# A change to a kernel

A Trainium2 kernel in Tile. Each change is traced through the code before it is run; then its result is given, and at the end why.

## The kernel

This version passes the check below. Parts that the changes do not touch are left out, as marked.

~~~python
import math
PLAN = {'wq': [[7, 'T1', 0, 'P'], [7, 'T1', 1, 'P'], [10, 'T2', 0, 'P'], [10, 'T2', 1, 'P'], [14, 'T1', 2, 'V'],
        [14, 'T1', 3, 'V'], [15, 'T2', 2, 'P'], [16, 'T2', 3, 'P'], [17, 'T3', 0, 'P'], [17, 'T3', 1, 'P'],
        [18, 'T4', 0, 'P'], [18, 'T4', 1, 'P'], [19, 'T3', 2, 'P'], [19, 'T3', 3, 'P'], [20, 'T4', 2, 'P'],
        [20, 'T4', 3, 'P']],
 'wo': [[4, 5, 1, 'P'], [4, 5, 0, 'P'], [5, 4, 1, 'P'], [12, 3, 1, 'V'], [9, 4, 3, 'P'], [7, 5, 2, 'P'],
        [10, 6, 2, 'P'], [8, 5, 3, 'P'], [11, 6, 1, 'P'], [13, 3, 0, 'P'], [14, 3, 3, 'P'], [12, 3, 2, 'P'],
        [5, 4, 0, 'P'], [11, 6, 0, 'P'], [9, 4, 2, 'P'], [12, 6, 3, 'P']],
 'keeps': [[8, 'B11', 0], [12, 'B11', 1], [13, 'B21', 0], [14, 'B21', 1], [11, 'T1', 0], [16, 'T1', 1],
           [19, 'T3', 0], [21, 'T3', 1]],
 'scaled': [[40, 1, 'A'], [49, 2, 'A'], [6, 0, 'A'], [40, 2, 'A'], [22, 0, 'A'], [55, 3, 'A'], [25, 3, 'A'],
            [3, 3, 'A'], [39, 0, 'A'], [22, 2, 'A'], [38, 3, 'A'], [62, 2, 'A'], [62, 0, 'A'], [54, 3, 'A'],
            [53, 0, 'A'], [60, 3, 'A'], [11, 2, 'A'], [55, 2, 'A'], [57, 0, 'A'], [12, 3, 'A'],
            [56, 3, 'A'], [39, 3, 'A'], [56, 2, 'A'], [13, 3, 'A'], [15, 0, 'A'], [21, 2, 'A'],
            [13, 2, 'A'], [4, 3, 'A'], [45, 2, 'A'], [49, 3, 'A'], [4, 2, 'A'], [6, 2, 'A'], [50, 0, 'A'],
            [6, 3, 'A'], [23, 3, 'A'], [31, 2, 'A'], [15, 2, 'A'], [41, 2, 'A'], [35, 2, 'A'], [2, 3, 'A'],
            [48, 2, 'A'], [36, 2, 'A'], [14, 2, 'A'], [17, 2, 'A'], [29, 3, 'A'], [7, 3, 'A'], [9, 2, 'A'],
            [17, 0, 'A'], [46, 3, 'A'], [57, 1, 'A'], [16, 3, 'A'], [45, 3, 'A']],
 'folds': 'PPPPPPPP',
 'b2': {'loads': [0, 1],
        'stats': [2, 3],
        'norms': [2, 3],
        'trans': [4, 4],
        'moves': [4, 4, 4, 4, 5, 5, 5, 5, 5, 5, 6, 6, 6, 6, 6, 6]},
 'b3': {'loads': [4, 5],
        'stats': [6, 7],
        'norms': [7, 7],
        'trans': [8, 8],
        'moves': [8, 8, 8, 8, 9, 9, 9, 9, 9, 9, 10, 10, 10, 10, 10, 10]},
 'norm2': 'PA',
 'norm3': 'AA',
 'SPLIT': 2,
 'rings': {'B11': [-10, -8], 'B21': [-9, -7], 'T1': [-6, -4], 'T3': [-1, 2]},
 'pslots': [list(range(-6, 8)), [-7, -6, -5, -4, -3, -2, -1, 0, 2, 3, 4, 5, 6, 7]],
 'xsums': [{'S1': -4, 'S2': -3, 'S4': -2, 'S3': 2}, {'S1': -5, 'S2': -4, 'S4': -3, 'S3': 1}],
 'foldat': [1, 1, 3, 3, 4, 5, 6, 7],
 'st0': [0, 0, 0, 0, 7, 1, 0, 0, 0, 0, 4, 1, 0, 3, 2, 0, 0, 0, 0, 2, 0, 0, 4, 3, 0, 1, 0],
 'stg': [0, 0, 0, 0, 5, 1, 0, 2, 3, 0, 1, 1, 0, 3, 0, 0, 0, 2, 0, 2, 2, 0, 2, 2, 0, 2, 0],
 'even': {'loads': [-22, -21],
          'stats': [-20, -19],
          'norms': [-18, -17],
          'trans': [-17, -16],
          'moves': [-13, -13, -13, -13, -13, -13, -13, -13, -12, -12, -12, -12, -12, -12, -12, -12]},
 'odd': {'loads': [-15, -14],
         'stats': [-13, -12],
         'norms': [-12, -11],
         'trans': [-10, -10],
         'moves': [-9, -9, -9, -9, -9, -9, -8, -8, -8, -8, -8, -8, -7, -7, -7, -7]},
 'aside': [0, 2, 3, 4, 5],
 'woload': [[0, 0, 3], [3, 0, -1], [3, 1, 1], [2, 0, 2], [2, 1, 2], [0, 1, 0]],
# ... lines 51 to 124 left out
AF = mybir.ActivationFunctionType
ALU = mybir.AluOpType
P = 128
HEADS = 32
LN_EPS = 1e-5
MASKED = 3.0e38
NO_SCORE = 1.0e38
# ... lines 132 to 143 left out
):
    nc = tc.nc
    B, S, D = x.shape
    T = mask.shape[2]
    HD = D // HEADS
    NC = D // P
    NQ = NC
    NH = P // HD
    NS = S // P
    NT = T // P
    NO = D // 512
    K = 32
    NA = P // K
    NI = T // (2 * K)
    assert NH == 4 and NS == 2 and NT == 2 and S == 256 and T == 256 and NA == 4
    NEG_SCALE = -1.0 / math.sqrt(HD)
    N = B * NQ
    const = ctx.enter_context(tc.tile_pool(name="const", bufs=1))
    xp = ctx.enter_context(tc.tile_pool(name="xp", bufs=2))
    rp = ctx.enter_context(tc.tile_pool(name="rp", bufs=PLAN.get('bufs',{}).get('rp',4)))
    lnp = ctx.enter_context(tc.tile_pool(name="lnp", bufs=2))
    kp = ctx.enter_context(tc.tile_pool(name="kp", bufs=2))
    vp = ctx.enter_context(tc.tile_pool(name="vp", bufs=PLAN.get('bufs',{}).get('vp',2)))
    atp = ctx.enter_context(tc.tile_pool(name="atp", bufs=3))
    ep = ctx.enter_context(tc.tile_pool(name="ep", bufs=PLAN.get('bufs',{}).get('ep',4)))
    ptp = ctx.enter_context(tc.tile_pool(name="ptp", bufs=PLAN.get('bufs',{}).get('ptp',3)))
    asp = ctx.enter_context(tc.tile_pool(name="asp", bufs=PLAN.get('bufs',{}).get('asp',3)))
    up = ctx.enter_context(tc.tile_pool(name="up", bufs=1))
    sm = ctx.enter_context(tc.tile_pool(name="sm", bufs=8))
    dram = ctx.enter_context(tc.tile_pool(name="dram", bufs=1, space=bass.MemoryType.DRAM))
    PS = bass.MemoryType.PSUM
    ps_s = ctx.enter_context(tc.tile_pool(name="ps_s", bufs=4, space=PS))
    ps_v = ctx.enter_context(tc.tile_pool(name="ps_v", bufs=2, space=PS))
    ps_q = ctx.enter_context(tc.tile_pool(name="ps_q", bufs=1, space=PS))
    ps_o = ctx.enter_context(tc.tile_pool(name="ps_o", bufs=1, space=PS))
    NK = D // P // 2
    ring = const.tile([P, NK, NK, P], F32, tag="ring", name="ring")
    ident = ring[:, 0, 0, :]
    make_identity(nc, ident)
    mhalf = const.tile([P, NS], F32, tag="mhalf", name="mhalf")
    nc.gpsimd.memset(mhalf, -0.5)
    ctx.enter_context(tc.manual_schedule())
    busy = ps_s.tile([P, P], F32, tag="sc", name="busy")
# ... lines 187 to 189 left out
    QP = PLAN.get('qp', {})
    at_end = []
    in_loop = []
    def issue(key, to, of):
        mode = QP.get(key, 0)
        if mode == 2 and key[0] == 'r' and key[:2] != 'ri':
            mode = 1
        if mode == 0 or not in_loop:
            nc.sync.dma_start(to, of)
        elif mode == 1:
            nc.gpsimd.dma_start(to, of)
        else:
            at_end.append(partial(nc.gpsimd.dma_start, to, of))
    def per(n):
        return f"{n}" if n < 24 or n >= 56 else f"%{n % 8}"
    def pb(b, first=4):
        return f"{b}_" if b < first or b == B - 1 else ""
    def load_x(b, s, h=None):
        if b not in xs:
            xs[b] = xp.tile([P, NS, D], F32, tag="x", name=f"x_{b}")
        cols = ds(0, D) if h is None else ts(h, 512)
        issue(f'x{pb(b)}{s}{h}', xs[b][:, s, cols], x[b, ts(s, P), cols])
    def load_k(n):
        b, g = divmod(n, NQ)
        ks[n] = kp.tile([P, 2, T], F32, tag="k", name=f"k_{n}")
        issue(
            f'k{per(n)}', ks[n], kv[b, g // 2, :, : 2 * T].rearrange("p (g t) -> p g t", g=2)
        )
    VSPLIT = PLAN.get('vsplit', 0)
    loaded, read = set(), set()
    VTAIL = PLAN.get('vtail', 0)
    VO = PLAN.get('vo', (0, 1, 2, 3))
    if VSPLIT:
        v_all = vp.tile([P, 2, NI, P], F32, tag="v", name="v_all")
    def load_v(n):
        b, g = divmod(n, NQ)
        assert n not in loaded, ('twice', n)
        if VSPLIT and not (VTAIL and n >= VTAIL):
            held = [m for m in loaded if m not in read and not (VTAIL and m >= VTAIL)]
            assert all(n < VSPLIT and m % 2 != n % 2 for m in held), (n, held)
        loaded.add(n)
        if n >= VSPLIT:
            loaded.add(n + 1)
        if VTAIL and n >= VTAIL:
            vs[n] = wq[:, VO[(n - VTAIL) // 2]].rearrange("p (g i) v -> p g i v", g=2)
        elif VSPLIT:
            vs[n - n % 2] = v_all
        else:
            vs[n] = vp.tile([P, 2, NI, P], F32, tag="v", name=f"v_{n}")
        of = kv[b, g // 2, :, 2 * T :].rearrange("p (g i v) -> p g i v", g=2, i=NI)
        if n < VSPLIT:
            issue(f'v{per(n)}', v_all[:, n % 2], of[:, n % 2])
        else:
            issue(f'v{per(n)}', vs[n], of)
    def load_res(b, s, h):
        rs[b, s, h] = rp.tile([P, 512], F32, tag="r", name=f"r_{b}_{s}_{h}")
        issue(f'r{pb(b, 2)}{s}{h}', rs[b, s, h], x[b, ts(s, P), ts(h, 512)])
    gam = const.tile([P, NC], F32, tag="gam", name="gam")
    bet = const.tile([P, NC], F32, tag="bet", name="bet")
    gs = const.tile([P, NC], F32, tag="gs", name="gs")
    turn = gs[:, :NK]
    qa = const.tile([P, NQ, S + 1], F32, tag="qa", name="qa")
    wq = const.tile([P, NC, NC, P], F32, tag="wq", name="wq")
    qlo = const.tile([P, NK, S], F32, tag="qlo", name="qlo")
    qhi = ring[:, 0:2].rearrange("p o (e c) q -> p (o e) (c q)", e=2)
    kept = {
        name: dram.tile([P, NK, NK * P], F32, tag=name, name=f"kept_{name}")
        for name in ("T1", "T3", "B11", "B21")
    }
    wo = const.tile([P, 7, NK, 512], F32, tag="wo", name="wo")
    B11, B21, B22, T1, T2, T3, T4 = range(7)
    B12 = T1
    def load_wq(o):
        nc.sync.dma_start(wq[:, o], wq_[o])
    def load_wo(which, pair):
        k, h = {B11: (0, 0), B21: (1, 0), B12: (0, 1), B22: (1, 1)}[which]
        rows = woT[ds((NK * k + 2 * pair) * P, 2 * P), ts(h, 512)]
        issue(
            f'wo{which}{pair}', wo[:, which, ts(pair, 2)], rows.rearrange("(c p) q -> p c q", c=2)
        )
    def sum_wo(which, c, engine=nc.gpsimd):
        a, b, op = {
            T3: (B22, B12, ALU.subtract), T2: (T3, B11, ALU.add),
            T4: (B21, T2, ALU.subtract), T1: (B12, B11, ALU.subtract),
        }[which]
        engine.tensor_tensor(wo[:, which, c], wo[:, a, c], wo[:, b, c], op)
    mks = {}
    def load_mask(b):
        mk = sm.tile([P, 2, T], U8, tag="mk", name=f"mk_{b}", bufs=1)
        nc.sync.dma_start(mk, mask[:, b : b + 2].to_broadcast([P, 2, T]))
        mks[b], mks[b + 1] = mk[:, 0], mk[:, 1]
# ... lines 281 to 299 left out
    WO_LOADS = PLAN.get('woload', [[B12, 0, -1], [B22, 0, -1], [B11, 0, -1], [B12, 1, -1], [B22, 1, -1], [B11, 1, -1]])
    for which, pair, slot in WO_LOADS:
# ... lines 302 to 305 left out
    def ln_stats(b, s, parts=range(3), later=None):
        if s == 0 and 0 in parts:
            mvs[b] = sm.tile([P, NS, 2], F32, tag="mv", name=f"mv_{b}", bufs=2)
            rstds[b] = sm.tile([P, NS], F32, tag="rstd", name=f"rstd_{b}", bufs=2)
        if 0 in parts:
            sts[b, s] = sm.tile([P, 2, 6], F32, tag="st", name=f"st_{b}_{s}", bufs=2)
        for h in range(2):
            if h in parts:
                nc.vector.bn_stats(sts[b, s][:, h, :], xs[b][:, s, ts(h, 512)])
        if 2 not in parts:
            return
        nc.vector.bn_aggr(mvs[b][:, s, :], sts[b, s].rearrange("p h k -> p (h k)"))
        ve = sm.tile([P, 1], F32, tag="ve", name=f"ve_{b}_{s}", bufs=2)
        nc.vector.tensor_scalar(ve, mvs[b][:, s, 1:2], LN_EPS, None, ALU.add)
        def pow_():
            nc.gpsimd.tensor_tensor(rstds[b][:, s : s + 1], ve, mhalf[:, :1], ALU.pow)
        if later is None:
            pow_()
        else:
            later.append(pow_)
    def ln_norm(b, s, engine):
        if engine is nc.scalar:
            shift = sm.tile([P, 1], F32, tag="shift", name=f"shift_{b}_{s}", bufs=2)
            nc.gpsimd.tensor_scalar(
                shift, mvs[b][:, s, 0:1], rstds[b][:, s : s + 1], -1.0, ALU.mult, ALU.mult
            )
            engine.activation(
                xs[b][:, s, :], xs[b][:, s, :], AF.Identity,
                bias=shift, scale=rstds[b][:, s : s + 1],
            )
            return
        engine.tensor_scalar(
            xs[b][:, s, :], xs[b][:, s, :], mvs[b][:, s, 0:1], rstds[b][:, s : s + 1],
            ALU.subtract, ALU.mult,
        )
    xnT0 = lnp.tile([P, NC, S + 1], F32, tag="xnT", name="xnT_0")
    xnTs[0] = lambda c: xnT0[:, c, :]
    px0 = {}
    def transpose_x0(s):
        for g in range(2):
            px0[s, g] = ps_v.tile([P, NC // 2, P], F32, tag="pv", name=f"px0_{s}_{g}")
            for i in range(NC // 2):
                nc.tensor.transpose(
                    px0[s, g][:, i, :], xs[0][:, s, ts(NC // 2 * g + i, P)], ident
                )
    def copy_x0(s, c, engine):
        to, pt = xnT0[:, c, ts(s, P)], px0[s, c // (NC // 2)][:, c % (NC // 2), :]
        g, b = gam[:, c : c + 1], bet[:, c : c + 1]
        if engine is nc.scalar:
            nc.scalar.activation(to, pt, AF.Identity, bias=b, scale=g)
        else:
            nc.vector.tensor_scalar(to, pt, g, b, ALU.mult, ALU.add)
    def first_q(s, chunks=range(NC)):
        if s == 0:
            pqs[0] = ps_q.tile([P, 512], F32, tag="pq", name="pq_0")
        cols = ds(0, P) if s == 0 else ds(P, P + 1)
        for c in chunks:
            nc.tensor.matmul(
                pqs[0][:, cols], wq[:, 0, c, :], xnT0[:, c, cols],
                start=(c == chunks[0]), stop=(c == chunks[-1]),
            )
        nc.scalar.activation(qa[:, 0, cols], pqs[0][:, cols], AF.Copy, scale=NEG_SCALE)
    xes, px1 = {}, {}
    def transpose_x1(p):
        if p == 0:
            tile_ = lnp.tile([P, NC * (S + 1)], F32, tag="xnT", name="xnT_1")
            px1["to"] = tile_[:, : NC * S].rearrange("p (c t) -> p c t", c=NC)
            xnTs[1] = lambda c: px1["to"][:, c, :]
        pt = px1[p] = ps_v.tile([P, 2, S], F32, tag="pv", name=f"px1_{p}")
        for i in range(2):
            for s in range(NS):
                nc.tensor.transpose(pt[:, i, ts(s, P)], xs[1][:, s, ts(2 * p + i, P)], ident)
    def copy_x1(p):
        nc.scalar.copy(px1["to"][:, ts(p, 2), :], px1.pop(p))
    def blocks_x(b, s):
        if s == 0:
            xes[b] = xp.tile([P, NA, NC, NS, K], F32, tag="x", name=f"xe_{b}")
        nc.vector.transpose(
            xes[b][:, :, :, s, :],
            xs[b][:, s, :].rearrange("p (c q k) -> p q c k", c=NC, q=NA),
        )
    def move_x(b, part):
        if 0 in part:
            tile_ = lnp.tile([P, NC * (S + 1)], F32, tag="xnT", name=f"xnT_{b}")
            xnT = tile_[:, : NC * S].rearrange(
                "p (a c s k) -> p a c s k", a=NA, c=NC, s=NS
            )
            to_move[b] = xnT
            xnTs[b] = lambda c: xnT[:, :, c, :, :]
        for i in part:
            a, q = i % NA, (i + i // NA) % NA
            issue(f'mv{pb(b)}{i}', to_move[b][ts(q, K), a], xes[b][ts(a, K), q])
    to_move, pqs = {}, {}
    def make_q(n, second=False, chunks=range(NC)):
        b, o = divmod(n, NQ)
        if chunks[0] == 0:
            if second:
                bank = ps_o.tile([P, 512], F32, tag="po", name=f"pq_{n}")
            else:
                bank = ps_q.tile([P, 512], F32, tag="pq", name=f"pq_{n}")
            pqs[n] = bank[:, : S + 1] if b == 0 else bank[:, :S]
        for c in chunks:
            nc.tensor.matmul(
                pqs[n], wq[:, o, c, :], xnTs[b](c), start=(c == 0), stop=(c == NC - 1),
            )
    def copy_q(n):
        b, o = divmod(n, NQ)
        if b == 0:
            nc.scalar.activation(qa[:, o], pqs.pop(n), AF.Copy, scale=NEG_SCALE)
        else:
            nc.scalar.activation(
                qa[:, o, :S], pqs.pop(n), AF.Identity, bias=qa[:, o, S : S + 1],
            )
    def fold(o, engine):
        engine.tensor_tensor(
            wq[:, o], wq[:, o], gs.unsqueeze(2).to_broadcast([P, NC, P]), ALU.mult
        )
    SPLIT = 2
    PRODUCTS_Q = (
        ("P1", 0), ("P2", 0), ("P1", 1), ("P2", 1), ("P5", 0), ("P6", 0), ("P3", 0),
        ("P5", 1), ("P6", 1), ("P3", 1), ("P7", 0), ("P4", 0), ("P7", 1), ("P4", 1),
    )
    FACTORS = {
        "P1": ("A11", "B11"), "P2": ("A12", "B21"), "P3": ("S4", "B22"), "P4": ("A22", "T4"),
        "P5": ("S1", "T1"), "P6": ("S2", "T2"), "P7": ("S3", "T3"),
    }
    W_AT = {"B11": (0, 0), "B21": (0, NK), "B12": (NK, 0), "B22": (NK, NK),
            "T2": (NK, 0), "T3": (0, 0), "T4": (0, NK)}
    X_AT = {"A11": (0, 0), "A12": (0, 1), "A21": (1, 0), "A22": (1, 1),
            "S1": (1, 0), "S2": (0, 0), "S4": (0, 1), "S3": (1, 0)}
    def weights(name, o, k=1):
        if name == "T1":
            return ring[:, ds(o, k)]
        first, c = W_AT[name]
        return wq[:, ds(first + o, k), ds(c, NK)]
    LOADED = {("B11", 0): 2, ("B21", 0): 0, ("B11", 1): 1, ("B21", 1): 2, ("T1", 0): 0, ("T1", 1): 1,
              ("T3", 0): 2, ("T3", 1): 0}
    def weights_of(b, name, half):
        if b > 2 and (name, half) in LOADED:
            at = LOADED[name, half]
            return wq[:, ds(4 - 2 * at, 2), ds(0, NK)] if at else ring[:, 2:4]
        return weights(name, 2 * half, 2)
    def sum_wq(to, o, engine=nc.gpsimd):
        a, b = {"T1": ("B12", "B11"), "T2": ("B22", "T1"), "T3": ("T2", "B11"), "T4": ("B21", "T2")}[to]
        engine.tensor_tensor(weights(to, o), weights(a, o), weights(b, o), ALU.subtract)
    def keep_wq(name, half):
        issue(
            f'kept{name}{half}',
            kept[name][:, ts(half, 2)].rearrange("p o (c q) -> p o c q", c=NK),
            weights(name, 2 * half, 2),
        )
    def load_ring(b, name, half):
        issue(
            f'ring{pb(b)}{name}{half}', weights_of(b, name, half),
            kept[name][:, ts(half, 2)].rearrange("p o (c q) -> p o c q", c=NK),
        )
    def x_part(b, name):
        row, k = X_AT[name]
        return to_move[b + row][:, :, ts(k, NK)]
    def sum_x(b, name, part):
        one, two, op = {
            "S1": ("A21", "A22", ALU.add), "S2": ("S1", "A11", ALU.subtract),
            "S4": ("A12", "S2", ALU.subtract), "S3": ("A22", "S2", ALU.subtract),
        }[name]
        to, one, two = (
            x_part(b, of)[:, ts(part, 2)].rearrange("p a c s k -> p a (c s k)") for of in (name, one, two)
        )
        nc.gpsimd.tensor_tensor(to, one, two, op)
    def query_product(b, p):
        name, half = PRODUCTS_Q[p]
        begins = name not in ("P2", "P4")
        if begins:
            pqs[b] = ps_q.tile([P, 2, S], F32, tag="pq", name=f"pq_{b}_{name}")
        x_, w_ = FACTORS[name]
        x_, w = x_part(b, x_), weights_of(b, w_, half)
        for o in range(2):
            for c in range(NK):
                nc.tensor.matmul(
                    pqs[b][:, o, :], w[:, o, c], x_[:, :, c].rearrange("p a s k -> p s a k"),
                    start=begins and o + c == 0, stop=c == NK - 1, skip_group_check=True,
                )
# ... lines 487 to 499 left out
        to, of = {
            "P6": (qlo, qlo), "P3": (c12, qhi), "P7": (qhi, qhi), "P4": (qlo, qlo),
        }[name]
        nc.vector.tensor_tensor(to if name == "P3" else to[:, two], pqs[b], of[:, two], ALU.add)
        if name == "P6":
            after.append(partial(nc.gpsimd.tensor_tensor, qhi[:, two], qhi[:, two], qlo[:, two], ALU.add))
    after = []
    def query(n):
        b, o = divmod(n, NQ)
        if b < 2 or b % 2 == 0:
            return qa[:, o]
        return qlo[:, o] if o < NK else qhi[:, o - NK]
    mbs, scs, pTs, pvs, ats, pos = {}, {}, {}, {}, {}, {}
    def mask_bias(b):
        mbs[b] = sm.tile([P, T], F32, tag="mb", name=f"mb_{b}", bufs=1)
        nc.vector.tensor_scalar(mbs[b], mks.pop(b), 1.0, -MASKED, ALU.subtract, ALU.mult)
    def scores(n, part=range(NS)):
        if 0 in part:
            scs[n] = [
                ps_s.tile([P, NS, T], F32, tag="sc", name=f"sc_{n}_{j}") for j in range(NH)
            ]
        for s in part:
            for j in range(NH):
                r = slice(j * HD, (j + 1) * HD)
                nc.tensor.matmul(
                    scs[n][j][:, s, :], query(n)[r, ts(s, P)], ks[n - n % 2][r, n % 2, :],
                    start=True, stop=True,
                )
    def softmax(*args):
        for _ in softmax_parts(*args):
            pass
    tails = []
    nexts = []
    SCALED_BY = {}
    ENGINES = {"P": nc.gpsimd, "A": nc.scalar, "V": nc.vector}
    for q, j, e in PLAN.get("scaled", [[q, 3, "A"] for q in range(6, 16)]):
        SCALED_BY[q, j] = ENGINES[e]
    def softmax_parts(n, copies=(), ahead=(), between=(), hooks={}, fill=()):
        fill = list(fill)
        def fill_in():
            if fill:
                fill.pop(0)()
        pss = scs[n]
        pT = pTs[n] = ptp.tile([P, 2, NI, NH, NS, K], F32, tag="pT", name=f"pT_{n}")
        pc = asp.tile([P, NI, NH, NS, K], F32, tag="pc", name=f"pc_{n}")
        es, mns, dens = {}, {}, {}
        def exps(j, part=range(NS)):
            if 0 in part:
                es[j] = ep.tile([P, NS, T], F32, tag="e", name=f"e_{n}_{j}")
                mns[j] = sm.tile([P, NS], F32, tag="mn", name=f"mn_{n}_{j}")
                dens[j] = sm.tile([P, NS], F32, tag="den", name=f"den_{n}_{j}")
# ... lines 551 to 560 left out
        def normalize(j):
# ... lines 562 to 564 left out
            rden = sm.tile([P, NS], F32, tag="rden", name=f"rden_{n}_{j}")
# ... lines 566 to 575 left out
        def blocks(j):
            nc.vector.transpose(
                pT[:, :, :, j, :, :].rearrange("p a i s k -> p (a i) s k"),
                es[j].rearrange("p s (b t) -> p b s t", t=K),
            )
        def aside(j):
            nc.scalar.copy(pc[:, :, ts(j, 2)], pT[:, 1, :, ts(j, 2)])
# ... lines 583 to 638 left out
            def rank(mode):
                return 0 if mode < 2 else (10 if late else 1) if mode == 2 else mode
# ... lines 641 to 670 left out
    def values_pair(n):
        both = [
            ps_v.tile([P, 2, 2, NS, K], F32, tag="pv", name=f"pv_{n}_{r}") for r in range(2)
        ]
        for i in range(2):
            values(n + i, [tile_[:, i] for tile_ in both])
    def values(n, to=None):
        pvs[n] = to or [
            ps_v.tile([P, 2, NS, K], F32, tag="pv", name=f"pv_{n}_{r}") for r in range(2)
        ]
        assert n in loaded, ('none', n)
# ... lines 682 to 692 left out
    def copy_at(n):
        b, c = divmod(n, NQ)
        k, c = divmod(c, NK)
        if c == 0:
            ats[b, k] = atp.tile([P, NK, NS, NA, K], F32, tag="at", name=f"at_{b}_{k}")
        for r, pv in enumerate(pvs.pop(n)):
            nc.scalar.copy(
                ats[b, k][:, c, :, ts(r, 2), :], pv.rearrange("p a s k -> p s a k")
            )
    PRODUCTS = (
# ... lines 703 to 706 left out
    STEPS = ((0, 0, 0), (4, 0, 3), (0, 1, 2), (0, 2, 2), (0, 2, 1), (0, 1, 2), (0, 0, 3), (0, 1, 2),
             (0, 2, 0))
    ENDS = ((0, 0, 2), (0, 0, 5), (0, 0, 5)) + ((0, 0, 4),) * 4 + ((0, 0, 0),)
    ENDS_TO = {2: (0, 0), 3: (0, 1), 4: (1, 1), 5: (1, 0), 6: (1, 1), 7: (0, 1)}
    def steps_of(b):
        if b == B - 2:
            return ENDS
        if b == 0:
            if 'st0' in PLAN:
                return tuple(tuple(PLAN['st0'][3 * i : 3 * i + 3]) for i in range(9))
            return STEPS[:1] + ((0, 6, 0), (0, 2, 0), (0, 4, 1), (0, 3, 1)) + STEPS[5:]
        if b in (2, 4):
            return tuple(tuple(PLAN['ste'][3 * i : 3 * i + 3]) for i in range(9))
        if b in P1_ASIDE and 'stg' in PLAN:
            return tuple(tuple(PLAN['stg'][3 * i : 3 * i + 3]) for i in range(9))
        return STEPS[:1] + ((0, 7, 0),) + STEPS[2:] if b in P1_ASIDE else STEPS
    assert all(sum(map(sum, steps_of(b))) == len(PRODUCTS) * NK for b in range(B - 1))
    def operand(b, name):
        if name in ("S2", "S1"):
            return s2s[b]
        s, k = {"A11": (0, 0), "A12": (0, 1), "A21": (1, 0), "A22": (1, 1),
                "S3": (1, 0), "S4": (0, 1)}[name]
        return ats[b, k][:, :, s].rearrange("p c a k -> p c (a k)")
    def sum_at(b, name, c=slice(0, NK)):
        if name == "S2" and c.start == 0:
            s2s[b] = up.tile([P, NK, P], F32, tag="s2", name=f"s2_{b}")
        one, two, op = {
            "S3": ("A11", "A21", ALU.subtract), "S2": ("A22", "S3", ALU.subtract),
            "S1": ("S2", "A11", ALU.add), "S4": ("A12", "S2", ALU.subtract),
        }[name]
        nc.gpsimd.tensor_tensor(
            operand(b, name)[:, c], operand(b, one)[:, c], operand(b, two)[:, c], op
        )
    s2s, p1s, p1_pos = {}, {}, {}
    def product_steps(b, steps):
        for step in steps:
# ... lines 743 to 746 left out
            if b == B - 2 and name in ("A12", "S2"):
                begins = name == "A12"
                if begins and c == 0:
                    po_q[0] = ps_q.tile([P, 512], F32, tag="pq", name=f"po_{b}_{name}")
                po = po_q[0] if begins else po
            elif b in P1_ASIDE and name == "A11":
                if c == 0:
                    p1_pos[b] = ps_q.tile([P, 512], F32, tag="pq", name=f"po_{b}_{name}")
                po = p1_pos[b]
            elif begins and c == 0:
                po = pos[b] = ps_o.tile([P, 512], F32, tag="po", name=f"po_{b}_{name}")
# ... lines 758 to 762 left out
    def keep_p1(b):
        p1s[b] = up.tile([P, 512], F32, tag="p1", name=f"p1_{b}")
        nc.scalar.copy(p1s[b], p1_pos.get(b) or pos[b])
    po_q, ends_kept = [None], {}
    def copy_po(b, i):
        if "tile" not in ends_kept:
            tile_ = lnp.tile([P, NC * (S + 1)], F32, tag="xnT", name="ends")
            ends_kept["tile"] = tile_[:, : 4 * 512].rearrange("p (i q) -> p i q", i=4)
        ends_kept[i] = ends_kept["tile"][:, i % 4]
        nc.scalar.copy(ends_kept[i], pos[b])
    def take_po_q(b):
        nc.vector.tensor_tensor(p1s[b], po_q[0], p1s[b], ALU.add)
        ends_kept[2] = p1s[b]
    def add_kept(b, i, s, h):
        r = rs[b, s, h]
        nc.gpsimd.tensor_tensor(r, r, ends_kept[i], ALU.add)
    def send(b, s, h):
        issue(f'out{pb(b, 2)}{s}{h}', out[b, ts(s, P), ts(h, 512)], rs.pop((b, s, h)))
    def add_p1(b, s, h):
        r = rs[b, s, h]
        nc.gpsimd.tensor_tensor(r, r, p1s[b], ALU.add)
    def take(b, s, h):
        r = rs[b, s, h]
        nc.vector.tensor_tensor(r, pos[b], r, ALU.add)
    def store(b, s, h, po=None):
        r = rs.pop((b, s, h))
        nc.vector.tensor_tensor(r, pos[b] if po is None else po, r, ALU.add)
        issue(f'out{pb(b, 2)}{s}{h}', out[b, ts(s, P), ts(h, 512)], r)
    end_sums = {"S1": ring[:, 0], "S2": ring[:, 1], "S4": ring[:, 2]}
    end_p1 = ring[:, 3].rearrange("p c q -> p (c q)")
    def end_operand(name):
        return end_sums[name] if name in end_sums else operand(B - 1, name)
    def end_sum(chunks, engine):
        for name, one, two, op in (
            ("S2", "A22", "S3", ALU.subtract), ("S1", "S2", "A11", ALU.add),
            ("S4", "A12", "S2", ALU.subtract),
        ):
            engine.tensor_tensor(
                end_operand(name)[:, chunks], end_operand(one)[:, chunks],
                end_operand(two)[:, chunks], op,
            )
    def end_steps(po, name, which, chunks, begins=(), cols=slice(0, 512)):
        for c in chunks:
            nc.tensor.matmul(
                po, end_operand(name)[:, c], wo[:, which, c, cols],
                start=c in begins, stop=True, skip_group_check=True,
            )
    def end_add(r, po):
        nc.vector.tensor_tensor(r, po, r, ALU.add)
    START = 3
    new_qs, halves, made = [], {}, START
    for n in range(N):
        k = 0 if n == NQ + 1 else min(1, NQ * SPLIT - made)
        if 1 <= n <= NQ and n % 2 == 0:
            made += 1
        new_qs.append(range(made, made + k))
        made += k
        if 1 <= n <= NQ:
            halves[n] = made if n % 2 else made - 2
    PAIRED = range(SPLIT, B, 2)
    products = {
        NQ * b + slot: (b, p) for b in PAIRED for p, slot in enumerate(PLAN["pslots"][b > SPLIT])
    }
    assert len(products) == len(PAIRED) * len(PRODUCTS_Q)
    assert not any(n in products and new_qs[n] for n in range(N)) and made == NQ * SPLIT
    x_sums = {n: [] for n in range(N)}
    for b in PAIRED:
        for name, slot in PLAN["xsums"][b > SPLIT].items():
            x_sums[NQ * b + slot].append((b, name))
    loads, stats, norms, trans, moves, biases, masks = (
        {n: [] for n in range(N)} for _ in range(7)
    )
    for b in range(1, B):
        first = NQ * (b - b % 2)
        if b == 1:
            when = dict(moves=())
        elif b in (2, 3):
            when = PLAN[f"b{b}"]
        else:
            when = {
                key: [first + slot for slot in slots]
                for key, slots in PLAN["odd" if b % 2 else "even"].items()
            }
        for table, key in (
            (loads, "loads"), (stats, "stats"), (norms, "norms"), (trans, "trans"),
        ):
            for i, n in enumerate(when.get(key, ())):
                table[n].append((b, i))
        for n in range(N):
# ... lines 852 to 857 left out
    WO_SUMS = PLAN.get("wo", [(3, T3, 0), (4, T3, 1), (5, T2, 0), (6, T2, 1), (7, T3, 2), (8, T3, 3), (8, T2, 2),
        (9, T2, 3), (10, T4, 0), (11, T4, 1),(11,T4, 2), (12, T4, 3), (12, T1, 0), (13, T1, 1),(13,T1, 2),
        (14, T1, 3)])
    WQ_SUMS = PLAN["wq"]
# ... lines 862 to 869 left out
    KEEPS = PLAN["keeps"]
    kept_at = {(name, half): n for n, name, half in KEEPS}
    RINGS = PLAN["rings"]
    at = {PRODUCTS_Q[p]: n for n, (b, p) in products.items() if b == SPLIT}
    foldat = PLAN.get('foldat', range(NQ))
    for o in range(NK):
# ... lines 876 to 881 left out
        assert where["T3", o] > kept_at["B11", h] >= foldat[2 * h + 1] and where["T3", o] > at["P1", h]
        assert where["T4", o] > kept_at["B21", h] >= foldat[2 * h + 1] and where["T4", o] > at["P2", h]
        assert where["T1", o] < kept_at["T1", h] and (h == 1 or kept_at["T1", 0] <= at["P5", 0])
        assert where["T3", o] < kept_at["T3", h]
        assert where_o[T3, o] < where_o[T2, o] < where_o[T4, o] < where_o[T1, o]
        for which, pair, slot in WO_LOADS:
            assert pair != o // 2 or where_o[T2 if which == B11 else T3, o] > slot
        assert where_o[T3, o] >= 0 and where_o[T4, o] >= 3 + o // 2
    for table, first in ((steps_of(0), True), (steps_of(3), False)):
        t = [3 * i + p for i, row in enumerate(table) for p, k in enumerate(row) for _ in range(k)]
        assert len(t) == 28
        if not first or 0 in P1_ASIDE:
            assert t[3] <= 4 and t[4] >= 3 and t[7] >= 5 and t[7] <= 7 and t[0] >= 2
        for lo, hi, k in ((8, 10, 8), (11, 13, 12), (14, 19, 16), (20, 22, 20), (23, 25, 24)):
            assert lo <= t[k] and t[k + 3] <= hi, (t, k)
        if first:
            for k in range(28):
                which, c = PRODUCTS[k // 4][1], k % 4
                if (which, c) in where_o:
                    assert where_o[which, c] < NQ + t[k] // 3, (which, c)
    S3_SLOTS = [(b, NQ * b + {0: NQ, 1: NQ - 1}.get(b, NQ - 2)) for b in range(B)]
    FOLDS_AT = {}
    begun, ended = {q: -1 for q in range(START)}, {q: -1 for q in range(START)}
    for n in range(N):
        for q in new_qs[n]:
            begun[q] = ended[q] = n
        if n in halves:
            (begun if n % 2 else ended)[halves[n]] = n
    for o, n in enumerate(PLAN.get('foldat', range(NQ))):
        FOLDS_AT.setdefault(n, []).append(o)
        assert ended[o] <= n < begun[NQ + o] and n >= (-1 if o < START else 0), (o, n, ended[o], begun[NQ + o])
    away, rings = {n: [] for n in range(N)}, {n: [] for n in range(N)}
    for n, name, half in KEEPS:
        away[n].append(partial(keep_wq, name, half))
    for b in PAIRED[1:]:
        for name, slots in RINGS.items():
            for half, slot in enumerate(slots):
                rings[NQ * b + slot].append(partial(load_ring, b, name, half))
    ln_stats(0, 0)
    first_parts = (0, 1, 2) if PLAN.get('head') else (1, 2)
    if not PLAN.get('head'):
        ln_stats(0, 1, (0,))
    ln_norm(0, 0, nc.vector)
    ln_stats(0, 1, first_parts)
    transpose_x0(0)
    early, late = ((0, 1, 2, 6, 3, 7), (5, 4)) if PLAN.get('head') else ((0, 1, 2, 3, 6, 7), (4, 5))
    on_vector = (5, 6, 7) if PLAN.get('head') else (6, 7)
    for c in early + late:
        copy_x0(0, c, nc.vector if c in on_vector else nc.scalar)
    nc.gpsimd.tensor_copy(xnT0[:, :, S], bet)
    nc.gpsimd.tensor_scalar(gs, gam, NEG_SCALE, 1.0, ALU.mult, ALU.mult)
    ln_norm(0, 1, nc.vector)
    first_q(0, early + late)
    mask_bias(0)
    transpose_x0(1)
    scores(0, (0,))
    for c in range(NC):
        copy_x0(1, c, nc.scalar if c < NC // 2 else nc.vector)
    first = softmax_parts(0, (partial(copy_q, 1), partial(copy_q, 2)), (), (), {}, [
        partial(ln_stats, 1, 0), partial(ln_stats, 1, 1),
        partial(ln_norm, 1, 0, nc.vector),
    ])
    next(first)
    first_q(1)
    make_q(1, second=True, chunks=range(2))
    if 0 in FOLDS_AT.get(-1, ()):
        fold(0, ENGINES[PLAN.get('folds', 'PPPPPPPP')[0]])
    next(first)
    scores(0, (1,))
    make_q(1, second=True, chunks=range(2, NC))
    make_q(2)
    for _ in first:
        pass
    for o in FOLDS_AT.get(-1, ()):
# ... lines 956 to 958 left out
    V_EARLY = {int(k): v for k, v in PLAN.get('vearly', {}).items()}
    assert all((k % 2 == 0 or k < VSPLIT) and k >= 2 for k in V_EARLY)
    PAIRS = PLAN.get('pairs', [])
# ... lines 962 to 964 left out
    for b in range(B - 1):
# ... lines 966 to 975 left out
        ):
            evacuations[NQ * (b + 1) + i].append((what[0], b, *what[1:]))
    def project_steps(n, place):
        for one in steps.get((n, place), ()):
            product_steps(*one)
    AGAIN = PLAN.get('again', (N - 4, N - 4))
    in_loop.append(True)
    for n in range(N):
# ... lines 984 to 988 left out
        V_LATE = PLAN.get('vlate', {})
# ... lines 990 to 1004 left out
        for row, slot in enumerate(PLAN.get('rs0' if n < 2 * NQ - 3 else 'rs', (0, 1, 2, 3))):
            one, late = divmod(n - NQ - slot, NQ)
            if late == 0 and 0 <= one < B - 1 and (one == 0) == (n < 2 * NQ - 3):
                between.append(partial(load_res, one, *((0, 0), (0, 1), (1, 1), (1, 0))[row]))
        between += [partial(load_x, *args) for args in loads[n]]
        between += [partial(load_mask, one) for one in masks[n]]
        for which, pair, slot in WO_LOADS:
            if n == slot:
                between.append(partial(load_wo, which, pair))
        if n in (3, 4):
            between.append(partial(load_wo, B21, n - 3))
        for s in range(NS):
            if n == AGAIN[s]:
                if s == 0:
                    again = xp.tile([P, NS, D], F32, tag="x", name="x_again")
                between.append(partial(issue, f'again{s}', again[:, s, :], x[B - 1, ts(s, P), :]))
        if V_LATE.get(str(n - 1)) == 'z':
            between.append(partial(load_v, n - 1))
        if n + 1 in V_EARLY and V_EARLY[n + 1] == "z":
            between.append(partial(load_v, n + 1))
        if n + 1 < N:
            scores(n + 1)
        project_steps(n, 0)
        hooks, now, behind = {}, [], []
        for what, one, *args in evacuations[n]:
            if one == B - 2:
                now.append(partial(what, one, *args))
            else:
                place = 0 if i in (3, 4, 6) or i < 3 and what is not add_p1 else "soon" if i == 2 else 1
                if one in (2, 4) and what is keep_p1:
                    place = "soon"
                if one not in P1_ASIDE and i in (1, 2):
                    place = "p1" if what is keep_p1 else "soon"
                hooks.setdefault(place, []).append(partial(what, one, *args))
        if n in PAIRS:
            values_pair(n - 3)
        elif n >= 2 and n + 1 not in PAIRS:
            values(n - 2)
        project_steps(n, 1)
        copies = [partial(copy_q, q) for q in new_q]
        if n in halves and n % 2 == 0:
            make_q(halves[n], second=True, chunks=range(NC // 2, NC))
            copies.insert(0, partial(copy_q, halves[n]))
        for q in new_q:
            make_q(q)
        if n in products:
            query_product(*products[n])
            copies.append(partial(copy_product, *products[n]))
        for one in now:
            one()
        fill = []
        if n < 2:
            transpose_x1(2 * n)
            transpose_x1(2 * n + 1)
            fill = [partial(copy_x1, 2 * n), partial(copy_x1, 2 * n + 1)]
        elif n <= NQ:
            fill = [partial(ln_stats, *args, parts=(i,)) for args in stats[n] for i in range(3)]
            fill += [partial(blocks_x, *args) for args in trans[n]]
        if n + 1 < N:
            softmax(n + 1, copies, ahead, between, hooks, fill)
        else:
            copy_at(n - 2)
            while tails:
                tails.pop()()
            for load in ahead + between:
                load()
# ... lines 1071 to 1076 left out
        for args in norms[n]:
# ... lines 1078 to 1081 left out
        for args in moves[n]:
            move_x(*args)
        for one in away[n]:
            one()
        for one in biases[n]:
# ... lines 1087 to 1090 left out
        for one, slot in S3_SLOTS:
            if n == slot:
                sum_at(one, "S3")
        if b >= 0:
            for name in {2: ("S4",), 3 if b == B - 2 else 5: ("S1",)}.get(i, ()):
                sum_at(b, name)
            if i == 0 and b == B - 2:
                sum_at(b, "S2", slice(0, NK - 1))
        while after:
            after.pop(0)()
        for one, name in x_sums[n]:
            for part in range(2):
                sum_x(one, name, part)
        if b == B - 2:
            if i > 2:
                add_kept(b, i, *ENDS_TO[i])
        elif b >= 0 and i == 2 and b in P1_LATE:
            add_p1(b, 0, 0)
        elif b >= 0 and i in (3, 4, 5):
            add_p1(b, *{3: (0, 1), 4: (1, 1), 5: (1, 0)}[i])
        for one in later:
            one()
        if n in halves and n % 2:
            make_q(halves[n], second=True, chunks=range(NC // 2))
        for o in FOLDS_AT.get(n, ()):
            fold(o, ENGINES[PLAN.get("folds", "PPPPPPPP")[o]])
        for one in sums[n]:
            one()
        while at_end:
            at_end.pop(0)()
        if N - NQ + 2 < n < N - 1:
            c = n - (N - NQ + 3)
            if c == 0:
                last = ps_q.tile([P, 512], F32, tag="pq", name="po_last")
            end_steps(last, "A11", B11, (c,), (0,))
    assert not at_end and not nexts
    in_loop.clear()
    send(B - 2, *ENDS_TO[7])
    add_kept(B - 2, 2, *ENDS_TO[2])
    send(B - 2, *ENDS_TO[2])
    r00, r01, r10, r11 = (again[:, s, ts(h, 512)] for s in range(NS) for h in range(2))
    def end_store(s, h, cols=slice(0, 512)):
        nc.sync.dma_start(
            out[B - 1, ts(s, P), ds(512 * h + cols.start, cols.stop - cols.start)],
            again[:, s, ds(512 * h + cols.start, cols.stop - cols.start)],
        )
    nc.scalar.copy(end_p1, last)
# ... lines 1138 to 1140 left out
    to_c11, to_c21, to_c22, to_c12 = (
        ps_s.tile([P, 512], F32, tag="sc", name=f"po_end_{i}") for i in range(4)
    )
    for c in range(2):
        end_steps(to_c11, "A12", B21, (c,), (0,))
        end_steps(to_c21, "A22", T4, (c,), (0,))
# ... lines 1147 to 1149 left out
    end_steps(last, "S3", T3, range(NK))
    end_add(r10, last)
    end_add(r11, last)
    s2t2 = ps_o.tile([P, 512], F32, tag="po", name="po_end_s2")
    end_steps(s2t2, "S2", T2, range(2), (0,))
# ... lines 1155 to 1158 left out
    end_steps(to_c22, "S1", T1, range(2), (0,))
    end_steps(s2t2, "S2", T2, (2,))
    for r in (r01, r10, r11):
        end_add(r, s2t2)
    end_steps(to_c22, "S1", T1, (2,))
    end_steps(to_c11, "A12", B21, (2,))
    end_steps(to_c21, "A22", T4, (2,))
    end_steps(to_c22, "S2", T2, (3,))
    end_steps(to_c22, "S1", T1, (3,))
# ... lines 1168 to 1170 left out
    end_steps(to_c21, "A22", T4, (3,))
    end_steps(to_c21, "S2", T2, (3,))
    end_add(r10, to_c21)
    end_store(1, 0)
    end_steps(to_c11, "A12", B21, (3,))
    end_add(r00, to_c11)
    end_store(0, 0)
    for cols in (first_cols, last_cols):
        po = to_c12[:, cols] if cols.start == 0 else ps_v.tile([P, P], F32, tag="pv", name="po_end")
        end_steps(po, "S4", B22, range(NK), (0,), cols)
        end_add(r01[:, cols], po)
        end_store(0, 1, cols)
def kernel(x, ctx_4096, mask_BxS2_bf1, L0_xattn_Wq, L0_xattn_Wout, L0_xattn_ln_gamma, L0_xattn_ln_beta):
# ... lines 1184 to 1188 left out
    B, T, D = v.shape
# ... lines 1190 to 1193 left out
    values = np.tile(values.reshape(B, D // 256, 64, 4 * T), (1, 1, 2, 1))
# ... lines 1195 to 1209 left out
    args = [
        nc.dram_tensor(n, a.shape, mybir.dt.from_np(a.dtype), kind="ExternalInput").ap()
        for n, a in arrays.items()
    ]
    args.append(nc.dram_tensor("out_0_dram", x.shape, F32, kind="ExternalOutput").ap())
# ... lines 1215 to 1219 left out
~~~

## The check

Each version is built for the chip and then run in the instruction-level simulator with its race detector on. The run must end, and the outputs must be finite and agree with the reference within bounds. A version can fail by a data race, a semaphore race, a deadlock, NaN or inf, wrong values, a read of memory that it has not written, or a refusal by the build. The simulator fills memory that was never written with NaN and refuses most reads of bytes that still belong to an earlier tile. Tile gives a tile its slot at its first write; tiles of one tag take their slots in the order in which the code first writes them, while other ready work may be reordered; a deadlock over slots is found when the kernel is built. The race detector takes semaphore waits and drains, with what follows from them, as order. Queue order serves between TensorE's matmuls and transposes, except in the row-tile case below; on another engine it does not order a compute instruction's write after an earlier compute instruction's read, whatever the distance. It also counts as data races, when nothing orders them, two engines on one PSUM bank and 32-partition quadrant, reads included; two matmuls from different row tiles of one tiling mode into one bank and quadrant; and two Pool instructions in which different Q7 cores both read or both write the same 16 partitions, the cores being counted from each operand's start partition. A wait on an engine's compute instruction covers its earlier compute instructions. Most reads of SBUF or PSUM bytes last written under another tensor's name are refused, padding included.

## Change 1, to the kernel above

~~~diff
--- before.py
+++ after.py
@@ -21,7 +21,7 @@
         'stats': [2, 3],
         'norms': [2, 3],
         'trans': [4, 4],
-        'moves': [4, 4, 4, 4, 5, 5, 5, 5, 5, 5, 6, 6, 6, 6, 6, 6]},
+        'moves': [5, 5, 5, 5, 5, 5, 5, 5, 6, 6, 6, 6, 6, 6, 6, 6]},
  'b3': {'loads': [4, 5],
         'stats': [6, 7],
         'norms': [7, 7],
@@ -33,7 +33,7 @@
  'rings': {'B11': [-10, -8], 'B21': [-9, -7], 'T1': [-6, -4], 'T3': [-1, 2]},
  'pslots': [list(range(-6, 8)), [-7, -6, -5, -4, -3, -2, -1, 0, 2, 3, 4, 5, 6, 7]],
  'xsums': [{'S1': -4, 'S2': -3, 'S4': -2, 'S3': 2}, {'S1': -5, 'S2': -4, 'S4': -3, 'S3': 1}],
- 'foldat': [1, 1, 3, 3, 4, 5, 6, 7],
+ 'foldat': [5, 6, 7, 8, 3, 3, 4, 4],
  'st0': [0, 0, 0, 0, 7, 1, 0, 0, 0, 0, 4, 1, 0, 3, 2, 0, 0, 0, 0, 2, 0, 0, 4, 3, 0, 1, 0],
  'stg': [0, 0, 0, 0, 5, 1, 0, 2, 3, 0, 1, 1, 0, 3, 0, 0, 0, 2, 0, 2, 2, 0, 2, 2, 0, 2, 0],
  'even': {'loads': [-22, -21],
@@ -247,6 +247,7 @@
     gam = const.tile([P, NC], F32, tag="gam", name="gam")
     bet = const.tile([P, NC], F32, tag="bet", name="bet")
     gs = const.tile([P, NC], F32, tag="gs", name="gs")
+    bs = bet
     turn = gs[:, :NK]
     qa = const.tile([P, NQ, S + 1], F32, tag="qa", name="qa")
     wq = const.tile([P, NC, NC, P], F32, tag="wq", name="wq")
@@ -350,7 +351,7 @@
                 )
     def copy_x0(s, c, engine):
         to, pt = xnT0[:, c, ts(s, P)], px0[s, c // (NC // 2)][:, c % (NC // 2), :]
-        g, b = gam[:, c : c + 1], bet[:, c : c + 1]
+        g, b = gs[:, c : c + 1], bs[:, c : c + 1]
         if engine is nc.scalar:
             nc.scalar.activation(to, pt, AF.Identity, bias=b, scale=g)
         else:
@@ -364,7 +365,7 @@
                 pqs[0][:, cols], wq[:, 0, c, :], xnT0[:, c, cols],
                 start=(c == chunks[0]), stop=(c == chunks[-1]),
             )
-        nc.scalar.activation(qa[:, 0, cols], pqs[0][:, cols], AF.Copy, scale=NEG_SCALE)
+        nc.scalar.copy(qa[:, 0, cols], pqs[0][:, cols])
     xes, px1 = {}, {}
     def transpose_x1(p):
         if p == 0:
@@ -376,7 +377,13 @@
             for s in range(NS):
                 nc.tensor.transpose(pt[:, i, ts(s, P)], xs[1][:, s, ts(2 * p + i, P)], ident)
     def copy_x1(p):
-        nc.scalar.copy(px1["to"][:, ts(p, 2), :], px1.pop(p))
+        pt = px1.pop(p)
+        for i in range(2):
+            c = 2 * p + i
+            nc.scalar.activation(
+                px1["to"][:, c, :], pt[:, i, :], AF.Identity,
+                bias=bs[:, c : c + 1], scale=gs[:, c : c + 1],
+            )
     def blocks_x(b, s):
         if s == 0:
             xes[b] = xp.tile([P, NA, NC, NS, K], F32, tag="x", name=f"xe_{b}")
@@ -410,16 +417,72 @@
             )
     def copy_q(n):
         b, o = divmod(n, NQ)
-        if b == 0:
-            nc.scalar.activation(qa[:, o], pqs.pop(n), AF.Copy, scale=NEG_SCALE)
-        else:
-            nc.scalar.activation(
-                qa[:, o, :S], pqs.pop(n), AF.Identity, bias=qa[:, o, S : S + 1],
-            )
+        nc.scalar.copy(qa[:, o] if b == 0 else qa[:, o, :S], pqs.pop(n))
     def fold(o, engine):
         engine.tensor_tensor(
             wq[:, o], wq[:, o], gs.unsqueeze(2).to_broadcast([P, NC, P]), ALU.mult
         )
+    H = NQ // 2
+    ring_ = ring.rearrange("p o c q -> p (o c q)")
+    h_s1 = ring_[:, ds(P, NK * (S + 1))].rearrange("p (c t) -> p c t", c=NK)
+    h_v = ring_[:, ds(P + NK * (S + 1), 2 * (S + 1))].rearrange("p (o t) -> p o t", o=2)
+    h_u = qlo.rearrange("p o t -> p (o t)")[:, : 2 * (S + 1)].rearrange("p (o t) -> p o t", o=2)
+    def spare(which, first):
+        return wo[:, which, ds(first, 2)].rearrange("p o q -> p (o q)")
+    H_T = {"T1": spare(T2, 0), "T2": spare(T3, 2), "T3": spare(T4, 0), "T4": spare(T4, 2)}
+    H_T = {k: v.rearrange("p (o c q) -> p o c q", o=2, c=NK) for k, v in H_T.items()}
+    H_T |= {
+        "B11": wq[:, ds(H, 2), :NK], "B21": wq[:, ds(H, 2), NK:],
+        "B12": wq[:, ds(H + 2, 2), :NK], "B22": wq[:, ds(H + 2, 2), NK:],
+    }
+    h_s3 = spare(T2, 2).rearrange("p (c t) -> p c t", c=NK)
+    H_X = {
+        "A11": lambda: xnT0[:, :NK], "A12": lambda: xnT0[:, NK:], "S2": lambda: xnT0[:, :NK, :S],
+        "S4": lambda: xnT0[:, NK:], "A21": lambda: px1["to"][:, :NK], "A22": lambda: px1["to"][:, NK:],
+        "S1": lambda: h_s1, "S3": lambda: h_s3,
+    }
+    def head_sum_w(to, o, engine=nc.gpsimd):
+        a, b = {"T1": ("B12", "B11"), "T2": ("B22", "T1"), "T3": ("T2", "B11"), "T4": ("B21", "T2")}[to]
+        engine.tensor_tensor(H_T[to][:, o], H_T[a][:, o], H_T[b][:, o], ALU.subtract)
+    def head_sum_x(to, part, engine=nc.gpsimd):
+        a, b, op = {
+            "S1": ("A21", "A22", ALU.add), "S2": ("S1", "A11", ALU.subtract),
+            "S4": ("A12", "S2", ALU.subtract), "S3": ("A22", "S2", ALU.subtract),
+        }[to]
+        to, a, b = (H_X[of]()[:, ts(part, 2), :S] for of in (to, a, b))
+        engine.tensor_tensor(to, a, b, op)
+    h_po = {}
+    def head_product(name):
+        begins = name not in ("P2", "P4")
+        x_, w = FACTORS[name]
+        x_, w = H_X[x_](), H_T[w]
+        if begins:
+            h_po[0] = ps_q.tile([P, 512], F32, tag="pq", name=f"ph_{name}_0")
+            h_po[1] = ps_o.tile([P, 512], F32, tag="po", name=f"ph_{name}_1")
+        wide = x_.shape[2]
+        for o in range(2):
+            for c in range(NK):
+                nc.tensor.matmul(
+                    h_po[o][:, :wide], w[:, o, c], x_[:, c], start=begins and c == 0, stop=c == NK - 1,
+                    skip_group_check=True,
+                )
+    def head_copy(name, o):
+        po = h_po[o]
+        if name in ("P1", "P2", "P5"):
+            to = {"P1": h_u[:, o], "P2": qa[:, H + o], "P5": h_v[:, o]}[name]
+            nc.scalar.copy(to, po[:, : S + 1])
+        elif name == "P6":
+            nc.vector.tensor_tensor(h_u[:, o, :S], po[:, :S], h_u[:, o, :S], ALU.add)
+            nc.gpsimd.tensor_tensor(h_v[:, o], h_v[:, o], h_u[:, o], ALU.add)
+        elif name == "P3":
+            nc.vector.tensor_tensor(qa[:, H + 2 + o], po[:, : S + 1], h_v[:, o], ALU.add)
+        elif name == "P7":
+            nc.vector.tensor_tensor(qa[:, H + 2 + o, :S], po[:, :S], h_v[:, o, :S], ALU.add)
+        elif name == "P4":
+            nc.vector.tensor_tensor(qa[:, H + o, :S], po[:, :S], h_u[:, o, :S], ALU.add)
+    HEAD_Q = {1: ("P1",), 2: ("P2",), 3: ("P5",), 4: ("P6", "P3"), 7: ("P7",), 8: ("P4",)}
+    HEAD_W = {0: ("T1", "T2"), 1: ("T3", "T4")}
+    HEAD_X = {1: ("S1",), 2: ("S2",), 3: ("S4", "S3")}
     SPLIT = 2
     PRODUCTS_Q = (
         ("P1", 0), ("P2", 0), ("P1", 1), ("P2", 1), ("P5", 0), ("P6", 0), ("P3", 0),
@@ -810,21 +873,16 @@
     def end_add(r, po):
         nc.vector.tensor_tensor(r, po, r, ALU.add)
     START = 3
-    new_qs, halves, made = [], {}, START
-    for n in range(N):
-        k = 0 if n == NQ + 1 else min(1, NQ * SPLIT - made)
-        if 1 <= n <= NQ and n % 2 == 0:
-            made += 1
-        new_qs.append(range(made, made + k))
-        made += k
-        if 1 <= n <= NQ:
-            halves[n] = made if n % 2 else made - 2
+    new_qs, halves = [range(0)] * N, {}
+    new_qs[0] = range(START, H)
+    for o in range(H):
+        new_qs[H + 1 + o] = range(NQ + o, NQ + o + 1)
     PAIRED = range(SPLIT, B, 2)
     products = {
         NQ * b + slot: (b, p) for b in PAIRED for p, slot in enumerate(PLAN["pslots"][b > SPLIT])
     }
     assert len(products) == len(PAIRED) * len(PRODUCTS_Q)
-    assert not any(n in products and new_qs[n] for n in range(N)) and made == NQ * SPLIT
+    assert not any(n in products and new_qs[n] for n in range(N))
     x_sums = {n: [] for n in range(N)}
     for b in PAIRED:
         for name, slot in PLAN["xsums"][b > SPLIT].items():
@@ -901,15 +959,9 @@
                     assert where_o[which, c] < NQ + t[k] // 3, (which, c)
     S3_SLOTS = [(b, NQ * b + {0: NQ, 1: NQ - 1}.get(b, NQ - 2)) for b in range(B)]
     FOLDS_AT = {}
-    begun, ended = {q: -1 for q in range(START)}, {q: -1 for q in range(START)}
-    for n in range(N):
-        for q in new_qs[n]:
-            begun[q] = ended[q] = n
-        if n in halves:
-            (begun if n % 2 else ended)[halves[n]] = n
-    for o, n in enumerate(PLAN.get('foldat', range(NQ))):
+    for o, n in enumerate(PLAN["foldat"]):
         FOLDS_AT.setdefault(n, []).append(o)
-        assert ended[o] <= n < begun[NQ + o] and n >= (-1 if o < START else 0), (o, n, ended[o], begun[NQ + o])
+        assert n >= (H + 1 + o if o < H else 2 if o < H + 2 else 4)
     away, rings = {n: [] for n in range(N)}, {n: [] for n in range(N)}
     for n, name, half in KEEPS:
         away[n].append(partial(keep_wq, name, half))
@@ -917,6 +969,8 @@
         for name, slots in RINGS.items():
             for half, slot in enumerate(slots):
                 rings[NQ * b + slot].append(partial(load_ring, b, name, half))
+    nc.gpsimd.tensor_scalar(gs, gam, NEG_SCALE, 1.0, ALU.mult, ALU.mult)
+    nc.gpsimd.tensor_scalar(bs, bs, NEG_SCALE, 1.0, ALU.mult, ALU.mult)
     ln_stats(0, 0)
     first_parts = (0, 1, 2) if PLAN.get('head') else (1, 2)
     if not PLAN.get('head'):
@@ -928,8 +982,8 @@
     on_vector = (5, 6, 7) if PLAN.get('head') else (6, 7)
     for c in early + late:
         copy_x0(0, c, nc.vector if c in on_vector else nc.scalar)
-    nc.gpsimd.tensor_copy(xnT0[:, :, S], bet)
-    nc.gpsimd.tensor_scalar(gs, gam, NEG_SCALE, 1.0, ALU.mult, ALU.mult)
+    nc.gpsimd.tensor_copy(xnT0[:, :, S], bs)
+    nc.gpsimd.tensor_copy(h_s1[:, :, S], bs[:, :NK])
     ln_norm(0, 1, nc.vector)
     first_q(0, early + late)
     mask_bias(0)
@@ -1025,14 +1079,15 @@
         if n + 1 < N:
             scores(n + 1)
         project_steps(n, 0)
-        hooks, now, behind = {}, [], []
+        hooks, now, ready = {}, [], []
         for what, one, *args in evacuations[n]:
             if one == B - 2:
                 now.append(partial(what, one, *args))
             else:
                 place = 0 if i in (3, 4, 6) or i < 3 and what is not add_p1 else "soon" if i == 2 else 1
                 if one in (2, 4) and what is keep_p1:
-                    place = "soon"
+                    ready.append(partial(what, one, *args))
+                    continue
                 if one not in P1_ASIDE and i in (1, 2):
                     place = "p1" if what is keep_p1 else "soon"
                 hooks.setdefault(place, []).append(partial(what, one, *args))
@@ -1047,6 +1102,15 @@
             copies.insert(0, partial(copy_q, halves[n]))
         for q in new_q:
             make_q(q)
+        for name in HEAD_Q.get(n, ()):
+            head_product(name)
+            for o in range(2):
+                if name in ("P6", "P3", "P1"):
+                    head_copy(name, o)
+                else:
+                    copies.append(partial(head_copy, name, o))
+        for one in ready:
+            one()
         if n in products:
             query_product(*products[n])
             copies.append(partial(copy_product, *products[n]))
@@ -1112,6 +1176,12 @@
             one()
         if n in halves and n % 2:
             make_q(halves[n], second=True, chunks=range(NC // 2))
+        for name in HEAD_W.get(n, ()):
+            for o in range(2):
+                head_sum_w(name, o)
+        for name in HEAD_X.get(n, ()):
+            for part in range(2):
+                head_sum_x(name, part)
         for o in FOLDS_AT.get(n, ()):
             fold(o, ENGINES[PLAN.get("folds", "PPPPPPPP")[o]])
         for one in sums[n]:
~~~

### Trace

1. The hunks, in order.
- PLAN: batch 2 `moves` start at slot 5; `foldat` becomes [5,6,7,8,3,3,4,4].
- `bs = bet`, an alias. `copy_x0` and `copy_x1` now apply `gs`, `bs`; `first_q` and `copy_q` become plain copies.
- New views: `h_s1`, `h_v` in `ring`; `h_u` in `qlo`; `H_T`, `h_s3` in `wo` and `wq`. `head_product` takes PSUM tags `pq` and `po`.
- `new_qs`: q3 at n=0, q8..q11 at n=5..8; `halves` is empty; the fold assert is replaced.
- Two Pool scalings ahead of `ln_stats`; column S is written in `xnT0` and `h_s1`.
- Loop: `behind` becomes `ready`; `keep_p1` for batches 2 and 4 moves ahead of `query_product`; head products, copies and sums are inserted.

2. Shapes. D=1024, NC=NQ=8, NK=4, H=4, S=256. `ring_` has 2048 columns: `ident` 0..128, `h_s1` 128..1156, `h_v` 1156..1670. `h_u` takes 514 of 1024. `spare` gives 1024 = 2×4×128, and `h_s3` is 4×256. Head outputs are at most 257 wide, within a bank. No SBUF tile is added. The Pool operands are all in SBUF and start at partition 0.

3. Asserts. `n >= H+1+o` gives 5,6,7,8; o=4,5 give 3≥2; o=6,7 give 4≥4. `kept_at["B11", h]` is 8≥6 and 12≥8; B21 is 13≥6 and 14≥8. Products begin at 16−6=10, after `new_qs[8]`. All printed asserts hold.

4. Algebra. S3 = A22−S2 = A11−A21, T3 = T2−B11 = B22−B12, T4 = B21−T2.
- C11 = P1+P2, accumulated in PSUM, goes to `qa[:, 4+o]`.
- `h_u` = P1+P6 and `h_v` = P5+`h_u`; C12 = P3+`h_v` and C22 = P7+`h_v`.
- C21 = (P7+P4 in PSUM)+`h_u`.
- Column S: `h_v` holds bs_lo·(B12−B11)+bs_lo·B11 = bs_lo·B12. The sums touch only `:S`, so S4's column S stays bs_hi and P3 adds bs_hi·B22. The bias for later batches is unchanged.

5. Are weights read after a fold, which would scale twice? `wq[:, 4:6]` is last read by P2 at n=2 and folded at the end of n=3. `wq[:, 6:8]` is last read by P3 at n=4, ahead of the fold at the end of n=4. `make_q(8+o)` at n=5+o precedes `fold(o)` in the same trip. `sum_wq` T1 at slot 7 reads chunks 0,1,4,5, folded at 5,6,3,3. Each read sees the intended scaling.

6. Is borrowed space overwritten early?
- Head T1 in `wo[T2,0:2]`: read at n=3, overwritten at slot 5.
- Head T2 in `wo[T3,2:4]`: read at n=4, overwritten at 7 and 8.
- Head T3 in `wo[T4,0:2]`: read at n=7, overwritten at 11.
- Head T4 in `wo[T4,2:4]`: read at n=8, overwritten at 10 and 12.
- `h_s3`: read at n=7, overwritten at 9.
- `ring[:, 0:2]` is written at 7, after P5 read `h_s1` at 3; `ring[:, 2:4]` at 14, after `h_v` is read at 7.
Every overwrite follows its last read.

7. Are queries ready and not clobbered? P2's copy is in `softmax(3)` and `scores(4)` is issued at n=3. P3 copies at n=4 and `scores(6)` follows at n=5. P7's copy writes `qa[:, 6:8]` in trip 7, after `scores(7)` at n=6. P4's copy lands in trip 8 and `scores(12)` is at n=11. For the x sums, S1 follows the `copy_x1` fills of n=1, S2 overwrites A11 after P1, and S4 overwrites A12 after P2. The order is sound.

8. Tag `xnT`, two slots. `xnT_2` is first written at n=5; `xnT0` is last read by P3 at n=4. `xnT_3` is moved at n=8, printed after `make_q(11)` and P4, the last readers of `xnT_1`. Both slots can be handed on, provided those matmuls run.

9. Tags `pq` and `po`, one slot each (`ps_q` and `ps_o`, `bufs=1`), trip by trip.
- n=0: `pq_3`, copied in `softmax(1)`.
- n=1, 2: `ph_P1_0` is held through P2; nothing else asks for the tag.
- n=3: P5 follows P2's copies. n=4: P6 and P3 copy at once.
- n=5, 6: `pq_8` and `pq_9`, each copied in its own trip.
- n=7: `make_q(10)` writes `pq_10`, then P7 needs the slot. The release is `copy_q(10)` on ScalarE, printed later but depending only on earlier TensorE work, so this is a stall and not a cycle.
- `po` stays with `ph_P7_1` until P4's copy in trip 8; `st0` row 0 is zero, so batch 0's projection steps start a trip later.

10. Trip n=8 on `pq`. `new_qs[8]` is q11. The code runs `for q in new_q: make_q(q)` before `for name in HEAD_Q.get(n, ())`. `make_q(11)` takes `ps_q.tile(..., tag="pq")` because `second` is False. The only slot belongs to `ph_P7_0`. For P4, `begins = name not in ("P2", "P4")` is False, so its matmuls accumulate into that same `h_po[0]`, and `head_copy("P4", 0)` reads it afterwards. So `pq_11`'s first matmul needs the release of `ph_P7_0`, the release needs P4's matmuls, and those are written behind `pq_11`'s on TensorE. The Trainium skill, "TensorE: Matmul & The Clock Gate", states that matmuls start and finish in queue order. In the written order this is a cycle on one engine.

11. Does any line break the cycle? No printed line puts P4 ahead of `make_q(11)` or gives q11 the other bank, and `po` is held by `ph_P7_1` in any case. The only escape is the scheduler lifting P4's ready matmuls over the blocked ones. The loop is traced under `tc.manual_schedule()`. As printed, the slot cannot be granted.

12. The rest. `ready` runs `keep_p1` earlier, which frees `pq` before `query_product` and only shortens a wait. The Pool scalings of `gs` and `bs` precede `copy_x0`, their first reader. The removed half-query path carried no explicit waits. The calls to `load_wq`, the loads of `gam` and `bet`, the binding of `new_q`, any use of `behind`, and `copy_product` are left out and are not judged.

13. Weighing. Values, borrowed space and asserts close. The one fault that the printed lines show is the single `pq` slot at n=8, wanted by `pq_11` while `ph_P7_0` still awaits matmuls written later on the same engine. A slot deadlock is found at build, ahead of anything a run could show. A pass would need P4 reordered ahead of `make_q(11)`. The forecast is a deadlock over the `pq` slot.

Verdict before the run: it deadlocks (chance of passing: 24 in 100).

### Result

The version deadlocked.

~~~text
DeadlockException: Deadlock detected!
Tile pq_11_1446 (needed by I-1447, InstMatmult from kernel.py::415) is waiting for a slot of tag 'pq' of pool 'ps_q' (bufs=1); all of that tag's slots are held by ph_P7_0_1299.
If the tiles on a line above must be live at the same time, raise bufs= for their tag or give some of them another tag.
  line 1285, in kernel: with tile.TileContext(nc) as tc:
~~~

## Trying a fix

Step 10 found it: `pq_11` from `make_q(11)` waits for the one `pq` slot (`bufs=1`) that `ph_P7_0` holds for P4, written later in trip 8. A repair can put P4 and its copies first there, while trip 7 keeps `make_q(10)` before P7.

~~~diff
--- before.py
+++ after.py
@@ -481,5 +481,5 @@
         elif name == "P4":
             nc.vector.tensor_tensor(qa[:, H + o, :S], po[:, :S], h_u[:, o, :S], ALU.add)
-    HEAD_Q = {1: ("P1",), 2: ("P2",), 3: ("P5",), 4: ("P6", "P3"), 7: ("P7",), 8: ("P4",)}
+    HEAD_Q = {1: ("P1",), 2: ("P2",), 3: ("P5",), 4: ("P6", "P3"), 7: ("P7",)}
     HEAD_W = {0: ("T1", "T2"), 1: ("T3", "T4")}
     HEAD_X = {1: ("S1",), 2: ("S2",), 3: ("S4", "S3")}
@@ -1101,4 +1101,7 @@
             make_q(halves[n], second=True, chunks=range(NC // 2, NC))
             copies.insert(0, partial(copy_q, halves[n]))
+        if n == NQ:
+            head_product("P4")
+            copies[:0] = [partial(head_copy, "P4", o) for o in range(2)]
         for q in new_q:
             make_q(q)
~~~

P4 now ends its accumulation before `pq_11` asks for the slot, and its VectorE copies stand before `copy_q(11)`, so the slot's release needs nothing behind `make_q(11)`. Trip 9 takes `pq` and `po` only after those copies. The risk lies in the left-out lines of `softmax_parts`, which place the copies, and in a race or a later slot wait that the build had not reached. The printed orders favour a pass. Chance of passing: 72 in 100.

The patched version gave wrong values.

~~~text
output 0 (8, 256, 1024): relative error 5.315e-02 (under 2e-2 is asked for); farthest at (6, 203, 138): -0.30939164757728577 for -0.8551175594329834
~~~

### A second try, on top of the first

The first fault is gone: the build passes the `pq` slot, and a fault it hid now shows as relative error 5.315e-02, farthest in batch 6. The change retimed the folds. The line `turn = gs[:, :NK]` lays a second value over the first four columns of `gs`, which every `fold` reads. Before the change the last fold stood at slot 7; `foldat` now puts `fold(3)` at the end of trip 8. The writer of `turn` is left out. It likely stores the difference of the two bias halves for `copy_product` once the old folds were over. If it runs in trip 8 ahead of the folds, `fold(3)` scales `wq[:, 3, :NK]` by it, and batches 2 to 7 inherit that. `turn` needs bytes no fold reads; `gam` has no printed reader after `gs` is made, and costs no space.

~~~diff
--- before.py
+++ after.py
@@ -249,5 +249,5 @@
     gs = const.tile([P, NC], F32, tag="gs", name="gs")
     bs = bet
-    turn = gs[:, :NK]
+    turn = gam[:, :NK]
     qa = const.tile([P, NQ, S + 1], F32, tag="qa", name="qa")
     wq = const.tile([P, NC, NC, P], F32, tag="wq", name="wq")
~~~

With `turn` in `gam`, `fold(3)` reads intact scales whenever `turn` is written, and the shape stays four columns with no new tile. The cause rests on a left-out writer: if `turn` is written before trip 8's folds, values should close; if it is written later, the error stays and lies elsewhere. A left-out late reader of `gam` is the smaller risk. No other printed slip was found in weights, borrowed space or queries. Chance of passing: 77 in 100.

The patched version passed the check.

The run confirms that moving `turn` off `gs` mends the values, since only that line changed between the tries. The writer of `turn` and its trip were guessed at, and the spread to batches 2 to 7 is not shown. The patched version, which was not run on a chip, cures both faults for the check. It gives up the order in which q11's matmuls stood ahead of P4's. The whole change stays.

## Why change 1 failed

Tag `pq` of `ps_q` has one slot, and a tile keeps it until its last access. An accumulation that spans two trips must therefore have its remaining matmuls and its copies written without need of any tile of that tag first written in between. In the kernel before the change, `make_q` used the same tag, but no head product held the slot across trips.

The second rule is for aliases: bytes lent to a second value must have had their last read as the first value before the second is written. `turn = gs[:, :NK]` shares four columns with the scales that `fold` reads over all of `gs`. The old `foldat` ended at slot 7, the new one at 8. With only the slot order mended the values were wrong; with `turn` in `gam`, and nothing else changed, the check passed. That bears out the overlap in `gs`. That the write falls ahead of `fold(3)` in trip 8 remains likely, since its line is left out. `gam` has no printed reader once `gs` is made.

On a chip. The build stops while the instructions are being ordered, so no program exists and nothing reaches a chip.

The trace in hindsight. Step 10 had the deadlock right. Step 11's open doubt, whether the scheduler would lift P4's matmuls over the blocked ones, is settled for this build: no reordering freed the slot.

Step 5 checked the order of reads and folds of `wq` but not the scales that the folds read. Its close, "Each read sees the intended scaling", and the words of step 13, "Values, borrowed space and asserts close", do not stand as to values and borrowed space, though the asserts do hold: after the first try the slot was granted and the values were wrong. Step 6 listed space that the change borrows, but not `turn`, a loan from `gs` that was there before and that the later fold ran into. The deadlock hid this, because it stops the build before any value is computed.

Step 6 holds on `h_v`, "read at 7": its columns 1156..1670 lie in `ring[:, 2:4]`, and P7's copies are issued in trip 7.

Step 10 rested on the left-out binding of `new_q`, and step 9's "a trip later" on the left-out mapping of `steps`.

To carry over. When a change spreads one PSUM accumulation over two loop trips on a `bufs=1` tag under `tc.manual_schedule()`, list every `tile()` of that tag written between the first matmul and the last read; any such tile whose matmuls are written ahead of the remaining ones closes a cycle. When it moves a read later, list every alias of the bytes read, old ones included, and find where each is written.
